# A change to a kernel

A Trainium2 kernel in raw Bass. Each change is traced through the code before it is run; then its result is given, and at the end why.

## The inputs

From the reference program:

~~~python
kernel_name = 'mk_gnn_preln_d1_gnn_r32_abf1c4'
~~~

The reference program's inputs, by name, type and shape:

~~~text
x: float32 [3125, 160]
src: int32 [53125]
dst: int32 [53125]
edge_attr_3: float32 [53125, 3]
edge_attr_64: float32 [53125, 64]
L0_gnn_W_skip0: float32 [64, 96]
L0_gnn_W_skip1: float32 [32, 32]
L0_gnn_W_nl0: float32 [64, 64]
L0_gnn_W_nl1: float32 [32, 32]
L0_gnn_W_fc1: float32 [64, 64]
L0_gnn_W_fc2: float32 [64, 224]
L0_gnn_W_out_s: float32 [96, 96]
L0_gnn_W_out_v: float32 [128, 32]
~~~

## The kernel

This version passes the check below. Parts that the changes do not touch are left out, as marked.

~~~python
from contextlib import ExitStack
import numpy as np
import concourse.bass as bass
from concourse import mybir
ALU = mybir.AluOpType
ACT = mybir.ActivationFunctionType
AXX = mybir.AxisListType.X
F32 = mybir.dt.float32
I32 = mybir.dt.int32
P = 128
N = 3125
E = 53125
S, V = 64, 32
F = S + 3 * V
FE = 64
NT = -(-N // P)
NPAD = NT * P
TILES = 416
HALF = TILES // 2
J = 4
GROUPS = TILES // J
BLOCKS = GROUPS // 2
UNROLL = 4
RING = 8
ROWS_RING = 16
GE = J * P
SO = S + V
M = SO + 3 * V
TABLE_ROWS = NPAD + P
DOT, SC, VE, CR, G_END = 0, V, V + S, V + S + 3 * V, V + S + 6 * V
E_W1, E_V, E_END = V + S, V + 2 * S, V + 2 * S + 6 * V
CHUNKS = ((0, E_W1), (E_W1, E_V + 2 * V), (E_V + 2 * V, E_END))
ROWS = tuple(b - a for a, b in CHUNKS)
Q = M
OUTS = M + V
CH = 5
EPS = 1e-5
W_FC1 = 0
W_FC2 = W_FC1 + P
W_MA = W_FC2 + 2 * S + 3 * V
W_MB = W_MA + SO
W_MC = W_MB + 3 * V
W_NS = W_MC + 3 * V
W_NV = W_NS + SO + S
W_ID = W_NV + 6 * V
W_LT = W_ID + P
W_DUMP = W_LT + P
W_END = W_DUMP + 1
NFC2 = 2 * S + 3 * V
STEPS = NT // CH
SCALES = ((0, 1), (1, 3), (3, 5))
LAST = [slice(a, min(a + n, NT)) for a, n in ((0, 5), (5, 5), (10, 5), (15, 5), (20, 3), (23, 2))]
TABLES = 3
BY_DVE = 3
ZR = 7
ZERO_RUNS = [(a, min(a + ZR, TABLE_ROWS // P)) for a in range(0, TABLE_ROWS // P, ZR)]
EARLY_GROUPS = 2
AHEAD = 7
SKEW = 3
LOOP = RING // 2
ROWS_LOOP = ROWS_RING // 2
WARM_UP = 2
PEEL = 2
TAIL = 4
PER_BLOCK = [len(range(t, 2 * J, TABLES)) for t in range(TABLES)]
DRAIN = BLOCKS - AHEAD
def table_of(b, p):
    turn = 2 * (b - DRAIN) if isinstance(b, int) and b > DRAIN else 0
    return (p + turn) % TABLES
def scattered(t, b, p):
    if isinstance(b, int) and b > DRAIN:
        return PER_BLOCK[t] * DRAIN + sum(table_of(k, q) == t for k in range(DRAIN, b + 1)
                                          for q in range(2 * J if k < b else p))
    return PER_BLOCK[t] * b + sum(q % TABLES == t for q in range(p))
def last_place(t):
    return max(p for p in range(2 * J) if table_of(BLOCKS - 1, p) == t)
ORDER = tuple(sorted(range(TABLES), key=last_place))
def tile_pairs(c):
    tt = LAST[c]
    return [slice(a, min(a + 2, tt.stop)) for a in range(tt.start, tt.stop, 2)]
PAIRED = [(c, p) for c in range(BY_DVE, len(LAST)) for p in tile_pairs(c)]
def valid(k, n):
    return not isinstance(k, int) or 0 <= k < n
def build_program(nc, x, wpack, edge_t, nodes_to, nodes_from, nodes_row, edge_vec, out):
    table = nc.dram_tensor("node_table", [NPAD, F], F32, kind="Internal").ap()
    sums = [nc.dram_tensor(f"sums_{j}", [TABLE_ROWS, M], F32, kind="Internal").ap() for j in range(TABLES)]
    with ExitStack() as ctx:
        def sb(name, shape, dt=F32):
            return ctx.enter_context(nc.sbuf_tensor(name, shape, dt))
        def ps(name, shape):
            return ctx.enter_context(nc.psum_tensor(name, shape, F32))
        def sem(name):
            return ctx.enter_context(nc.semaphore(name))
        w = sb("w", [P, W_END])
        ident = w[:, W_ID:W_ID + P]
        lower = w[:, W_LT:W_LT + P]
        x_sb = sb("x_sb", [P, NT, F])
        turn_space = sb("turn_space", [P, NT * F + NT * 2 * P])
        h_sb = turn_space[:, 0:NT * F].rearrange("p (t f) -> p t f", t=NT)
        spare = sb("spare", [P, max(NT * (S + M + 3 * V), UNROLL * J * (G_END + M))])
        node_out = spare[:, 0:NT * (S + M + 3 * V)].rearrange("p (t f) -> p t f", t=NT)
        bn = sb("bn", [P, NT, 6])
        mean_var = sb("mean_var", [P, NT, 2])
        node_std = sb("node_std", [P, 5, NT])
        eps = sb("eps", [P, 2])
        hT = turn_space[:, NT * F:].rearrange("p (t a n) -> p t a n", t=NT, a=2)
        zeros = sb("zeros", [P, ZR, M])
        rhat = sb("rhat", [P, TILES, 5])
        ef = sb("ef", [P, 2, GE])
# ... lines 110 to 113 left out
        rows_0 = sb("rows_0", [P, UNROLL, J, G_END])
# ... lines 115 to 125 left out
        before = sb("before", [P, 2, J, P])
# ... lines 127 to 132 left out
        vec = msg[:, :, :, :].rearrange("p k j f -> p (k j f)")[:, 0:3 * TILES].rearrange("p (t i) -> p t i", i=3)
        vlen = to_add_0[:, :, :, :].rearrange("p u j m -> p (u j m)")[:, 0:5 * TILES].rearrange("p (k t) -> p k t", k=5)
        hid_ps = ps("hid_ps", [P, GE])
        w_ps = [ps(f"w_ps{k}", [P, GE]) for k in range(2)]
        t_ps = [ps(f"t_ps{k}", [P, GE]) for k in range(2)]
        o_ps = [ps(f"o_ps{k}", [P, GE]) for k in range(2)]
        d_ps = ps("d_ps", [P, GE])
        w_in, vec_in = sem("w_in"), sem("vec_in")
        x_in = [sem(f"x_in{c}") for c in range(STEPS)]
        zero_set, zeroed, scaled = sem("zero_set"), sem("zeroed"), sem("scaled")
        eps_set, stats_ready, std_ready, rstd_ready, centered = (
            sem(n) for n in ("eps_set", "stats_ready", "std_ready", "rstd_ready", "centered"))
        small = sem("small")
        turned, turned_sb, projected, rows_ready, table_out, skip_out = (
            sem(n) for n in ("turned", "turned_sb", "projected", "rows_ready", "table_out", "skip_out"))
        sq_ready, len_ready, rhat_ready = (
            sem(n) for n in ("sq_ready", "len_ready", "rhat_ready"))
        features_in = [sem(f"features_in{k}") for k in range(2)]
        from_in = [sem(f"from_in{k}") for k in range(2)]
# ... lines 152 to 165 left out
        half_ready, total_ready, gate_ready, gated, out_ready, stored = (
            sem(n) for n in ("half_ready", "total_ready", "gate_ready", "gated", "out_ready", "stored"))
        x_d = x.rearrange("(p t) f -> p t f", t=NT)
        out_d = out.rearrange("(p t) f -> p t f", t=NT)
        table_d = table.rearrange("(p t) f -> p t f", t=NT)
        sums_d = [s[0:NPAD, :].rearrange("(p t) m -> p t m", t=NT) for s in sums]
        size = TABLES * CH * M
        part = [flat[:, k * size:(k + 1) * size].rearrange("p (j t m) -> p j t m", j=TABLES, t=CH)
                for flat, k in ((turn_space, 0), (turn_space, 1), (turn_space, 2), (spare, 0), (spare, 1), (spare, 2))]
        gates = to_add_0[:, :, :, :].rearrange("p u j m -> p (u j m)")[:, 0:NT * SO].rearrange("p (t s) -> p t s", s=SO)
        def landed(b, u, j):
            p = u % 2 * J + j
            t = table_of(b, p)
            return t, 16 * scattered(t, b, p + 1)
        def step_of(c):
            return slice(c * CH, (c + 1) * CH)
        block = ctx.enter_context(nc.Block())
        @block.sync
        def _(sp):
            for c in range(STEPS):
                sp.dma_start(x_sb[:, step_of(c), :], x_d[:, step_of(c), :]).then_inc(x_in[c], 16)
                if c == 0:
                    sp.dma_start(w[:], wpack).then_inc(w_in, 16)
                if c == 1:
                    sp.dma_start(vec, edge_vec).then_inc(vec_in, 16)
            sp.dma_start(to_idx[:], nodes_to).then_inc(to_in, 16)
            def load_features(b, par):
                if valid(b - 2, BLOCKS):
                    sp.wait_ge(fc1_done, b - 1)
                sp.dma_start(ef[:, par, :], edge_t[:, bass.ds(b * GE, GE)]).then_inc(features_in[par], 16)
            def load_from(b, par):
                if valid(b - 2, BLOCKS):
                    sp.wait_ge(idx_ready, 2 * b - 2)
                sp.dma_start(from_col[:, par, :], nodes_from[:, bass.ds(b * 2 * J, 2 * J)]).then_inc(from_in[par], 16)
                sp.dma_start(from_row[:, par, :],
                             nodes_row[:, bass.ds(b * 2 * GE, 2 * GE)].partition_broadcast(P)
                             ).then_inc(from_in[par], 16)
            for b in range(2):
                load_features(b, b)
            load_from(0, 0)
            sp.wait_ge(zero_set, 1)
            def clear(t, runs=ZERO_RUNS):
                for a, e in runs:
                    sp.dma_start(sums[t].rearrange("(p t) m -> p t m", p=P)[:, a:e, :],
                                 zeros[:, 0:e - a, :]).then_inc(zeroed, 16)
            clear(1)
            sp.dma_start(sums[0][NPAD:TABLE_ROWS, :], zeros[:, 0, :]).then_inc(zeroed, 16)
            for c in range(STEPS):
                sp.wait_ge(rows_ready, (c + 1) * CH)
                sp.dma_start(table_d[:, step_of(c), :], node_out[:, step_of(c), SO:SO + F]).then_inc(table_out, 16)
                clear(2, ZERO_RUNS[c:c + 1])
                sp.dma_start(sums_d[0][:, step_of(c), 0:SO], node_out[:, step_of(c), 0:SO]).then_inc(skip_out, 16)
                sp.dma_start(sums_d[0][:, step_of(c), SO:M], node_out[:, step_of(c), SO + F:]).then_inc(skip_out, 16)
            for b in range(LOOP):
                load_from(b + 1, (b + 1) % 2)
                load_features(b + 2, b % 2)
# ... lines 222 to 230 left out
            def load_sums(c, j, landed_in):
                n = LAST[c].stop - LAST[c].start
                sp.dma_start(part[c][:, j, 0:n], sums_d[j][:, LAST[c], :]).then_inc(landed_in[c], 16)
            first, second, last = ORDER
            for j in (first, second):
                sp.wait_ge(added[j], 16 * scattered(j, BLOCKS - 1, 2 * J))
                for c in range(BY_DVE):
                    load_sums(c, j, pairs_in)
            sp.wait_ge(added[last], 16 * scattered(last, BLOCKS - 1, 2 * J))
            for c in range(BY_DVE):
                load_sums(c, last, tables_in)
            for c in range(BY_DVE, len(LAST)):
                for j in ORDER:
                    load_sums(c, j, tables_in)
            for c, tt in enumerate(LAST):
                sp.wait_ge(out_ready, c + 1)
                sp.dma_start(out_d[:, tt, :], x_sb[:, tt, :]).then_inc(stored, 16)
            sp.wait_ge(stored, 16 * len(LAST))
        @block.gpsimd
        def _(pool):
            nc.gpsimd.memset(zeros[:], 0.0).then_inc(zero_set, 1)
            pool.wait_ge(vec_in, 16)
            for i in range(3):
                ins = nc.gpsimd.tensor_tensor(vlen[:, 2 + i, :], vec[:, :, i], vec[:, :, i], ALU.mult)
            ins.then_inc(sq_ready, 1)
            pool.wait_ge(sq_ready, 1)
            nc.gpsimd.tensor_tensor(vlen[:, 2, :], vlen[:, 2, :], vlen[:, 3, :], ALU.add).then_inc(sq_ready, 1)
            pool.wait_ge(sq_ready, 2)
            nc.gpsimd.tensor_tensor(vlen[:, 0, :], vlen[:, 2, :], vlen[:, 4, :], ALU.add).then_inc(sq_ready, 1)
            def gathers(b, v):
                for h in range(2):
                    if valid(b - ROWS_LOOP, BLOCKS):
                        pool.wait_ge(prod_ready, 4 * (b - ROWS_LOOP) + 2 * h + 2)
                    elif b == 0 and h == 0:
                        pool.wait_ge(table_out, 16 * STEPS)
                    elif b == UNROLL // 2 and h == 0:
                        pool.wait_ge(skip_out, 16 * 2 * STEPS)
                    for j in range(J):
                        pool.indirect_dma_start(
                            rows[2 * v + h][:, j, SC:CR], None, table,
                            bass.IndirectOffsetOnAxis(ap=to_idx[:, (2 * b + h) * J + j:(2 * b + h) * J + j + 1], axis=0),
                        ).then_inc(gathered[2 * v + h], 16)
            def scatters(b, v):
                for h in range(2):
                    pool.wait_ge(idx_ready, 2 * b + h + 1)
                    for j in range(J):
                        p = h * J + j
                        t = table_of(b, p)
                        if j % 2 == 0:
                            pool.wait_ge(sums_ready, 4 * b + 2 * h + 1 + j // 2)
                        if scattered(t, b, p) == 0:
                            pool.wait_ge(zeroed, 16 * (2 * len(ZERO_RUNS) + 1))
                        else:
                            pool.wait_ge(added[t], 16 * scattered(t, b, p))
                        pool.indirect_dma_start(
                            sums[t], bass.IndirectOffsetOnAxis(ap=add_idx[:, 2 * v + h, j:j + 1], axis=0),
                            to_add[2 * v + h][:, j, :], None, compute_op=ALU.add,
                        ).then_inc(added[t], 16)
            pool.wait_ge(to_in, 16)
            for b in range(AHEAD):
                gathers(b, b % ROWS_LOOP)
            for b in range(BLOCKS):
                if b + AHEAD < BLOCKS:
                    gathers(b + AHEAD, (b + AHEAD) % ROWS_LOOP)
                scatters(b, b % LOOP)
        @block.tensor
        def _(pe):
            pe.wait_ge(w_in, 16)
            for _ in range(WARM_UP):
                nc.tensor.matmul(d_ps[:], ident, w[:, 0:GE], start=True, stop=True)
            def turn_node(t):
                if t % CH == 0:
                    pe.wait_ge(centered, t // CH + 1)
                if t >= 2:
                    pe.wait_ge(turned_sb, t - 1)
                nc.tensor.transpose(t_ps[t % 2][0:3 * V, 0:P], h_sb[:, t, 0:3 * V], ident)
                nc.tensor.transpose(t_ps[t % 2][0:3 * V, P:2 * P], h_sb[:, t, S:F], ident).then_inc(turned, 1)
            def project_node(t):
                op = (o_ps + w_ps)[t % 4]
                pe.wait_ge(turned_sb, t + 1)
                if t >= 4:
                    pe.wait_ge(rows_ready, t - 3)
                nc.tensor.matmul(op[:, 0:SO + S], hT[0:S, t, 0, :], w[0:S, W_NS:W_NS + SO + S],
                                 start=True, stop=False, skip_group_check=True)
                nc.tensor.matmul(op[:, SO + S:SO + S + 6 * V], hT[0:3 * V, t, 1, :], w[0:3 * V, W_NV:W_NV + 6 * V],
                                 start=False, stop=True, skip_group_check=True).then_inc(projected, 1)
            turn_node(0)
            for t in range(NT):
                if t + 1 < NT:
                    turn_node(t + 1)
                project_node(t)
            def fc1(b, par, i):
                if not valid(b, BLOCKS):
                    return
                pe.wait_ge(features_in[par], 16 * (i + 1))
                if valid(b - 1, BLOCKS):
                    pe.wait_ge(hid_ready, b)
                nc.tensor.matmul(hid_ps[:], w[:, W_FC1:W_FC1 + P], ef[:, par, :],
                                 start=True, stop=True).then_inc(fc1_done, 1)
            def fc2(g, u, b):
                if not valid(g, GROUPS):
                    return
                par, h = u // 2, u % 2
                if h == 0:
                    pe.wait_ge(hid_ready, b + 1)
                if isinstance(g, int) and g == 0:
                    pe.wait_ge(rows_ready, NT)
                if valid(g - 1, GROUPS):
                    pe.wait_ge(prod_ready, 2 * g)
                for q in range(2):
                    cols = slice((2 * h + q) * P, (2 * h + q + 1) * P)
                    for m in range(2):
# ... lines 343 to 346 left out
                        if q == 1:
                            ins.then_inc(fc2_done, 1)
            def turn(g, u, c):
                if not valid(g, GROUPS):
                    return
                if c == 0:
                    pe.wait_ge(prod_ready, 2 * g + 2)
                if valid(g - 1, GROUPS) or c == 2:
                    pe.wait_ge(pT_ready, 3 * g + c - 1)
# ... lines 356 to 409 left out
            for k, (c, tt) in enumerate(PAIRED):
                n, a = tt.stop - tt.start, tt.start - LAST[c].start
                if a == 0:
                    pe.wait_ge(tables_in[c], 16 * TABLES)
                for j in range(TABLES):
                    ins = nc.tensor.matmul((w_ps + t_ps + o_ps)[k][:, 0:n * M], ident,
                                           part[c][:, j, a:a + n, :].rearrange("p t m -> p (t m)"),
                                           start=(j == 0), stop=(j == TABLES - 1), skip_group_check=True)
                ins.then_inc(pair_summed, 1)
        @block.scalar
        def _(act):
            act.wait_ge(eps_set, 1)
            nc.scalar.activation(eps[:, 1:2], eps[:, 0:1], ACT.Sqrt)
            def deviation(n):
                first, end = SCALES[n]
                tt = slice(first * CH, end * CH)
                act.wait_ge(stats_ready, end)
                nc.scalar.activation(node_std[:, 0, tt], mean_var[:, tt, 1], ACT.Sqrt,
                                     bias=eps[:, 0:1]).then_inc(std_ready, 1)
            def copy_node(t):
                act.wait_ge(turned, t + 1)
                nc.scalar.activation(hT[0:3 * V, t, :, :],
                                     t_ps[t % 2][0:3 * V, 0:2 * P].rearrange("p (a b) -> p a b", a=2),
                                     ACT.Copy).then_inc(turned_sb, 1)
            def copy_products(t):
                act.wait_ge(projected, t + 1)
                nc.scalar.activation(node_out[:, t, :], (o_ps + w_ps)[t % 4][:, 0:SO + S + 6 * V], ACT.Copy,
                                     scale=node_std[:, 1, t:t + 1]).then_inc(rows_ready, 1)
            deviation(0)
            for t in range(NT + 1):
                if t < NT:
                    copy_node(t)
                if t == NT // 2:
                    act.wait_ge(sq_ready, 3)
                    nc.scalar.activation(vlen[:, 1, :], vlen[:, 0, :], ACT.Sqrt).then_inc(len_ready, 1)
                for n, (first, end) in enumerate(SCALES):
                    if n > 0 and t == first * CH - 1:
                        deviation(n)
                    if t == first * CH + 1:
                        act.wait_ge(rstd_ready, n + 1)
                if t >= 1:
                    copy_products(t - 1)
            def hidden(b, par):
                if not valid(b, BLOCKS):
                    return
                act.wait_ge(fc1_done, b + 1)
                if valid(b - 2, BLOCKS):
                    act.wait_ge(fc2_done, 4 * b - 4)
                nc.scalar.activation(hid[:, par, :], hid_ps[:], ACT.Relu).then_inc(hid_ready, 1)
            def copy_turned(g, u, c):
                if not valid(g, GROUPS):
                    return
                act.wait_ge(prod_turned, 3 * g + c + 1)
                if valid(g - 2, GROUPS):
                    act.wait_ge(out_done, 2 * g - 2)
                nc.scalar.activation(pT[c][u % 2][:], t_ps[(3 * u + c) % 2][0:ROWS[c], :],
                                     ACT.Copy).then_inc(pT_ready, 1)
# ... lines 467 to 507 left out
            def gate(c, tt):
                nc.scalar.activation(gates[:, tt, :], part[c][:, 0, 0:tt.stop - tt.start, 0:SO],
                                     ACT.Sigmoid).then_inc(gate_ready, 1)
# ... lines 511 to 513 left out
            for k, (c, tt) in enumerate(PAIRED):
                n, a = tt.stop - tt.start, tt.start - LAST[c].start
                act.wait_ge(pair_summed, k + 1)
                nc.scalar.activation(part[c][:, 0, a:a + n, :].rearrange("p t m -> p (t m)"),
                                     (w_ps + t_ps + o_ps)[k][:, 0:n * M], ACT.Copy).then_inc(pair_copied, 1)
                if tt.stop == LAST[c].stop:
                    act.wait_ge(pair_copied, k + 1)
                    gate(c, LAST[c])
        @block.vector
        def _(dve):
            nc.vector.memset(eps[:, 0:1], EPS).then_inc(eps_set, 1)
            def statistics(c):
                dve.wait_ge(x_in[c], 16)
                for t in range(c * CH, (c + 1) * CH):
                    ins = nc.vector.bn_stats(bn[:, t, :], x_sb[:, t, :])
                ins.then_inc(small, 1)
                dve.wait_ge(small, small_at(1))
                for t in range(c * CH, (c + 1) * CH):
                    ins = nc.vector.bn_aggr(mean_var[:, t, :], bn[:, t, :])
                ins.then_inc(stats_ready, 1)
            count = [0]
            def small_at(n):
                count[0] += n
                return count[0]
            def refined(root, square, inv, t0, add):
                nc.vector.reciprocal(inv, root).then_inc(small, 1)
                dve.wait_ge(small, small_at(1))
                nc.vector.scalar_tensor_tensor(t0, square, add, inv, ALU.add, ALU.mult).then_inc(small, 1)
                dve.wait_ge(small, small_at(1))
                nc.vector.tensor_tensor(t0, t0, inv, ALU.mult).then_inc(small, 1)
                dve.wait_ge(small, small_at(1))
                nc.vector.tensor_scalar(t0, t0, -0.5, 1.5, ALU.mult, ALU.add).then_inc(small, 1)
                dve.wait_ge(small, small_at(1))
                return nc.vector.tensor_tensor(inv, inv, t0, ALU.mult)
            def center(c):
                dve.wait_ge(stats_ready, c + 1)
                for t in range(c * CH, (c + 1) * CH):
                    ins = nc.vector.tensor_scalar(h_sb[:, t, :], x_sb[:, t, :], mean_var[:, t, 0:1], 0.0,
                                                  ALU.subtract, ALU.max)
                ins.then_inc(centered, 1)
            def inverse(n):
                dve.wait_ge(std_ready, n + 1)
                tt = slice(SCALES[n][0] * CH, SCALES[n][1] * CH)
                refined(node_std[:, 0, tt], mean_var[:, tt, 1], node_std[:, 1, tt], node_std[:, 3, tt],
                        EPS).then_inc(rstd_ready, 1)
            for c in range(STEPS):
                statistics(c)
                center(c)
                for n, (first, end) in enumerate(SCALES):
                    if c + 1 == end:
                        inverse(n)
            dve.wait_ge(len_ready, 1)
            refined(vlen[:, 1, :], vlen[:, 0, :], vlen[:, 3, :], vlen[:, 2, :], 0.0).then_inc(small, 1)
            dve.wait_ge(small, small_at(1))
            for a, n in ((0, 3), (3, 2)):
                ins = nc.vector.tensor_tensor(rhat[:, :, a:a + n], vec[:, :, 0:n],
                                              vlen[:, 3, :].unsqueeze(2).broadcast_to([P, TILES, n]), ALU.mult)
            ins.then_inc(rhat_ready, 1)
            dve.wait_ge(w_in, 16)
            for r0 in range(0, P, V):
                for wc, n, scale in ((W_MA, SO, 1.0), (W_MB, 3 * V, 3 ** 0.5 if r0 < S else 1.0),
                                     (W_MC, 3 * V, 1.0 if r0 < V else 1.5 ** 0.5)):
                    if wc == W_MA and r0 >= SO:
                        continue
                    ins = nc.vector.tensor_scalar(w[r0:r0 + V, wc:wc + n], w[r0:r0 + V, wc:wc + n],
                                                  scale / 32.0, None, ALU.mult)
            ins.then_inc(scaled, 1)
            dve.wait_ge(scaled, 1)
            dve.wait_ge(rhat_ready, 1)
            def vecs(ap, n):
                return ap.rearrange("p j (i k) -> p j i k", i=n)
            def unit(g, a, n):
                return rhat[:, bass.ds(g * J, J), a:a + n].unsqueeze(3).broadcast_to([P, J, n, V])
            def cross_products(g, u, i):
                if not valid(g, GROUPS):
                    return
                dve.wait_ge(gathered[u], 16 * J * (i + 1))
                if valid(g - 1, GROUPS):
                    dve.wait_ge(crossed, g)
                for dst, i0, n, v0, r0 in ((0, 0, 2, 1, 2), (0, 2, 1, 0, 1), (1, 0, 1, 2, 1), (1, 1, 2, 0, 2),
                                           (2, 0, 3, 0, 0)):
                    ins = nc.vector.tensor_tensor(
                        vecs(crs[:, dst, :, i0 * V:(i0 + n) * V], n),
                        vecs(rows[u][:, :, VE + v0 * V:VE + (v0 + n) * V], n),
                        unit(g, r0, n), ALU.mult)
                ins.then_inc(products, 1)
            def cross_sums(g, u):
                if not valid(g, GROUPS):
                    return
                dve.wait_ge(products, g + 1)
                nc.vector.tensor_tensor(rows[u][:, :, CR:G_END], crs[:, 0], crs[:, 1], ALU.subtract)
                nc.vector.tensor_reduce(rows[u][:, :, DOT:SC], crs[:, 2].rearrange("p j (i k) -> p j k i", i=3),
                                        AXX, ALU.add).then_inc(crossed, 1)
# ... lines 607 to 642 left out
            def same_nodes(g, u, i):
                if not valid(g, GROUPS):
                    return
                par, h, k = u // 2 % 2, u % 2, u % 2
                dve.wait_ge(from_in[par], 32 * (2 * i + u // 4 + 1))
                if valid(g - 2, GROUPS):
                    dve.wait_ge(summed, 2 * g - 2)
                    dve.wait_ge(idx_ready, g - 1)
                for j in range(J):
                    row = from_row[:, par, (h * J + j) * P:(h * J + j + 1) * P]
                    col = from_col[:, par, h * J + j:h * J + j + 1]
                    nc.vector.tensor_scalar(same[:, k, j, :], row, col, None, ALU.is_equal)
                    nc.vector.scalar_tensor_tensor(before[:, k, j, :], row, col, lower, ALU.is_equal, ALU.mult,
                                                   accum_out=key[:, 0, k, j:j + 1])
                nc.vector.tensor_scalar(key[:, 1, k, :], from_col[:, par, h * J:(h + 1) * J], -1.0,
                                        w[:, W_DUMP:W_DUMP + 1], ALU.mult, ALU.add).then_inc(same_ready, 1)
            def repeats(g, u):
                if not valid(g, GROUPS):
                    return
                k = u % 2
                dve.wait_ge(same_ready, g + 1)
                nc.vector.scalar_tensor_tensor(key[:, 2, k, :], key[:, 0, k, :], 0.5, key[:, 1, k, :],
                                               ALU.is_gt, ALU.mult).then_inc(repeats_ready, 1)
            def rows_to_add(g, u, b):
                if not valid(g, GROUPS):
                    return
                par, h, k = u // 2 % 2, u % 2, u % 2
                dve.wait_ge(repeats_ready, g + 1)
                if valid(g - RING, GROUPS):
                    for j in range(J - TABLES, J):
                        t, n = landed(b - LOOP, u, j)
                        dve.wait_ge(added[t], n)
                nc.vector.tensor_tensor(add_idx[:, u, :], key[:, 2, k, :], from_col[:, par, h * J:(h + 1) * J],
                                        ALU.add).then_inc(idx_ready, 1)
# ... lines 677 to 696 left out
                same_nodes(g, g, 0)
                repeats(g, g)
                rows_to_add(g, g, g // 2)
            cross_products(0, 0, 0)
            cross_sums(0, 0)
            for u in range(ROWS_RING + SKEW):
                step(0, u)
# ... lines 704 to 706 left out
            for u in range(SKEW, GROUPS % ROWS_RING + TAIL - 2):
                step(GROUPS // ROWS_RING, u)
            def pair_total(c, tt):
                a, b, _ = ORDER
                pc = part[c][:, :, 0:tt.stop - tt.start]
                dve.wait_ge(pairs_in[c], 16 * 2)
                nc.vector.tensor_tensor(pc[:, a], pc[:, a], pc[:, b], ALU.add).then_inc(half_ready, 1)
            def total(c, tt):
                a, _, last = ORDER
                pc = part[c][:, :, 0:tt.stop - tt.start]
                dve.wait_ge(half_ready, c + 1)
                dve.wait_ge(tables_in[c], 16)
                nc.vector.tensor_tensor(pc[:, 0], pc[:, a], pc[:, last], ALU.add).then_inc(total_ready, 1)
            def finish(c, tt):
                n = tt.stop - tt.start
                pc, gt, xt = part[c][:, 0, 0:n], gates[:, tt, :], x_sb[:, tt, :]
                dve.wait_ge(gate_ready, c + 1)
                nc.vector.tensor_tensor(pc[:, :, 0:S], pc[:, :, 0:S], gt[:, :, 0:S], ALU.mult)
                vm = pc[:, :, SO:M].rearrange("p t (i k) -> p t i k", i=3)
                nc.vector.tensor_tensor(vm, vm, gt[:, :, S:SO].unsqueeze(2).broadcast_to([P, n, 3, V]),
                                        ALU.mult).then_inc(gated, 1)
                dve.wait_ge(gated, c + 1)
                nc.vector.tensor_tensor(xt[:, :, 0:S], xt[:, :, 0:S], pc[:, :, 0:S], ALU.add)
                xv = xt[:, :, S:F].rearrange("p t (k i) -> p t i k", i=3)
                nc.vector.tensor_tensor(xv[:, :, 0:2], xv[:, :, 0:2], vm[:, :, 1:3], ALU.add)
                nc.vector.tensor_tensor(xv[:, :, 2], xv[:, :, 2], vm[:, :, 0], ALU.add).then_inc(out_ready, 1)
            for c in range(BY_DVE):
                pair_total(c, LAST[c])
            for c, tt in enumerate(LAST):
# ... lines 736 to 740 left out
def pack_weights(skip0, skip1, nl0, nl1, fc1, fc2, out_s, out_v):
    w = np.zeros((P, W_END), np.float32)
    def put(r, c, a):
        w[r:r + a.shape[0], c:c + a.shape[1]] = a
    for h in range(2):
        put(FE * h, W_FC1 + FE * h, fc1)
        c = W_FC2
        w0, w1, w2, w3, w4 = fc2[:, 0:64], fc2[:, 64:128], fc2[:, 128:160], fc2[:, 160:192], fc2[:, 192:224]
        for a in (w3, w0, w1, w2, w4):
            put(FE * h, c, a)
            c += a.shape[1]
    put(0, W_MA, out_s[S:])
    put(V, W_MA, out_s[:S])
    put(0, W_MB + 2 * V, out_v[0:S])
    put(S, W_MB, out_v[S:S + V])
    put(S + V, W_MB + V, out_v[S:S + V])
    put(0, W_MC, out_v[S:S + V])
    for i in range(3):
        put(V + i * V, W_MC + (i + 1) % 3 * V, out_v[S + V:])
        w[i:3 * V:3, W_NV + i * V:W_NV + (i + 1) * V] = nl1
        w[i:3 * V:3, W_NV + (3 + (i + 1) % 3) * V:W_NV + (4 + (i + 1) % 3) * V] = skip1
    put(0, W_NS, skip0)
    put(0, W_NS + SO, nl0)
    put(0, W_ID, np.eye(P, dtype=np.float32))
    put(0, W_LT, np.tril(np.ones((P, P), np.float32), -1))
    w[:, W_DUMP] = NPAD + np.arange(P)
    return w
def kernel(x, src, dst, edge_attr_3, edge_attr_64, L0_gnn_W_skip0, L0_gnn_W_skip1, L0_gnn_W_nl0, L0_gnn_W_nl1,
           L0_gnn_W_fc1, L0_gnn_W_fc2, L0_gnn_W_out_s, L0_gnn_W_out_v):
    import concourse.bacc as bacc
    from concourse.bass_utils import run_bass_kernel_spmd
    def padded(a, n, fill=0):
        a = np.asarray(a)
        rest = np.full((n - a.shape[0],) + a.shape[1:], fill, a.dtype)
        return np.concatenate([a, rest])
    def in_blocks(a):
        tiles = padded(a, TILES * P, 1 if a.ndim == 2 else 0).reshape(2, BLOCKS, 2, J // 2, P, -1)
        return np.ascontiguousarray(tiles.transpose(1, 2, 0, 3, 4, 5)).reshape(TILES, P, -1)
    src, dst = np.asarray(src), np.asarray(dst)
    ea = np.asarray(edge_attr_3)
    ef = padded(edge_attr_64, TILES * P).reshape(2, HALF * P, FE).transpose(0, 2, 1).reshape(2 * FE, HALF * P)
    arrays = {
        "x": padded(x, NPAD),
        "wpack": pack_weights(*(np.asarray(a) for a in (
            L0_gnn_W_skip0, L0_gnn_W_skip1, L0_gnn_W_nl0, L0_gnn_W_nl1, L0_gnn_W_fc1, L0_gnn_W_fc2,
            L0_gnn_W_out_s, L0_gnn_W_out_v))),
# ... lines 787 to 793 left out
    aps = {n: nc.dram_tensor(n, a.shape, mybir.dt.from_np(a.dtype), kind="ExternalInput").ap()
           for n, a in arrays.items()}
    out = nc.dram_tensor("out", (NPAD, F), F32, kind="ExternalOutput").ap()
# ... lines 797 to 800 left out
~~~

## The check

Each version is built for the chip and then run in the instruction-level simulator with its race detector on. The run must end, and the outputs must be finite and agree with the reference within bounds. A version can fail by a data race, a semaphore race, a deadlock, NaN or inf, wrong values, a read of memory that it has not written, or a refusal by the build. The simulator fills memory that was never written with NaN and refuses most reads of bytes that still belong to an earlier tile.

## Change 1, to the kernel above

~~~diff
--- before.py
+++ after.py
@@ -35,20 +35,25 @@
 OUTS = M + V
 CH = 5
 EPS = 1e-5
-W_FC1 = 0
+W_ID = 0
+W_NA = W_ID + P
+W_NC = W_NA + SO + 6 * V + S - 2 * V
+W_NC_LAST = W_NC + 4 * 2 * V
+W_FC1 = W_NC_LAST + 2 * V
 W_FC2 = W_FC1 + P
 W_MA = W_FC2 + 2 * S + 3 * V
 W_MB = W_MA + SO
 W_MC = W_MB + 3 * V
-W_NS = W_MC + 3 * V
-W_NV = W_NS + SO + S
-W_ID = W_NV + 6 * V
-W_LT = W_ID + P
+W_LT = W_MC + 3 * V
 W_DUMP = W_LT + P
 W_END = W_DUMP + 1
+NA = W_NC - W_NA
+NODE_SKIP, NODE_ROWS = 2 * V, 2 * V + SO
 NFC2 = 2 * S + 3 * V
-STEPS = NT // CH
-SCALES = ((0, 1), (1, 3), (3, 5))
+QUADS = [slice(a, min(a + 4, NT)) for a in range(0, NT, 4)]
+STEPS = len(QUADS) - 1
+NODE_STEPS = QUADS[:-2] + [slice(QUADS[-2].start, NT)]
+SCALES = ((0, 1), (1, 2), (2, 4), (4, 6))
 LAST = [slice(a, min(a + n, NT)) for a, n in ((0, 5), (5, 5), (10, 5), (15, 5), (20, 3), (23, 2))]
 TABLES = 3
 BY_DVE = 3
@@ -96,14 +101,16 @@
         lower = w[:, W_LT:W_LT + P]
         x_sb = sb("x_sb", [P, NT, F])
         turn_space = sb("turn_space", [P, NT * F + NT * 2 * P])
-        h_sb = turn_space[:, 0:NT * F].rearrange("p (t f) -> p t f", t=NT)
+        h_quads = [turn_space[:, tt.start * F:tt.stop * F].rearrange("p (f t) -> p f t", t=tt.stop - tt.start)
+                   for tt in QUADS]
         spare = sb("spare", [P, max(NT * (S + M + 3 * V), UNROLL * J * (G_END + M))])
         node_out = spare[:, 0:NT * (S + M + 3 * V)].rearrange("p (t f) -> p t f", t=NT)
         bn = sb("bn", [P, NT, 6])
         mean_var = sb("mean_var", [P, NT, 2])
         node_std = sb("node_std", [P, 5, NT])
         eps = sb("eps", [P, 2])
-        hT = turn_space[:, NT * F:].rearrange("p (t a n) -> p t a n", t=NT, a=2)
+        hT = turn_space[:, NT * F:NT * (F + P)].rearrange("p (t n) -> p t n", t=NT)
+        hT_3 = turn_space[:, NT * (F + P):NT * (F + P) + len(QUADS) * P].rearrange("p (q n) -> p q n", n=P)
         zeros = sb("zeros", [P, ZR, M])
         rhat = sb("rhat", [P, TILES, 5])
         ef = sb("ef", [P, 2, GE])
@@ -137,7 +144,7 @@
         t_ps = [ps(f"t_ps{k}", [P, GE]) for k in range(2)]
         o_ps = [ps(f"o_ps{k}", [P, GE]) for k in range(2)]
         d_ps = ps("d_ps", [P, GE])
-        w_in, vec_in = sem("w_in"), sem("vec_in")
+        w_in, w_rest_in, vec_in = sem("w_in"), sem("w_rest_in"), sem("vec_in")
         x_in = [sem(f"x_in{c}") for c in range(STEPS)]
         zero_set, zeroed, scaled = sem("zero_set"), sem("zeroed"), sem("scaled")
         eps_set, stats_ready, std_ready, rstd_ready, centered = (
@@ -145,6 +152,7 @@
         small = sem("small")
         turned, turned_sb, projected, rows_ready, table_out, skip_out = (
             sem(n) for n in ("turned", "turned_sb", "projected", "rows_ready", "table_out", "skip_out"))
+        thirds_done, thirds_ready = sem("thirds_done"), sem("thirds_ready")
         sq_ready, len_ready, rhat_ready = (
             sem(n) for n in ("sq_ready", "len_ready", "rhat_ready"))
         features_in = [sem(f"features_in{k}") for k in range(2)]
@@ -177,17 +185,17 @@
             p = u % 2 * J + j
             t = table_of(b, p)
             return t, 16 * scattered(t, b, p + 1)
-        def step_of(c):
-            return slice(c * CH, (c + 1) * CH)
+        out_sb = rows_0[:, :, :, :].rearrange("p u j f -> p (u j f)")[:, 0:NT * F].rearrange("p (t f) -> p t f", t=NT)
         block = ctx.enter_context(nc.Block())
         @block.sync
         def _(sp):
             for c in range(STEPS):
-                sp.dma_start(x_sb[:, step_of(c), :], x_d[:, step_of(c), :]).then_inc(x_in[c], 16)
+                sp.dma_start(x_sb[:, NODE_STEPS[c], :], x_d[:, NODE_STEPS[c], :]).then_inc(x_in[c], 16)
                 if c == 0:
-                    sp.dma_start(w[:], wpack).then_inc(w_in, 16)
-                if c == 1:
+                    sp.dma_start(w[:, 0:W_FC1], wpack[:, 0:W_FC1]).then_inc(w_in, 16)
+                if c == 2:
                     sp.dma_start(vec, edge_vec).then_inc(vec_in, 16)
+            sp.dma_start(w[:, W_FC1:W_END], wpack[:, W_FC1:W_END]).then_inc(w_rest_in, 16)
             sp.dma_start(to_idx[:], nodes_to).then_inc(to_in, 16)
             def load_features(b, par):
                 if valid(b - 2, BLOCKS):
@@ -210,12 +218,13 @@
                                  zeros[:, 0:e - a, :]).then_inc(zeroed, 16)
             clear(1)
             sp.dma_start(sums[0][NPAD:TABLE_ROWS, :], zeros[:, 0, :]).then_inc(zeroed, 16)
-            for c in range(STEPS):
-                sp.wait_ge(rows_ready, (c + 1) * CH)
-                sp.dma_start(table_d[:, step_of(c), :], node_out[:, step_of(c), SO:SO + F]).then_inc(table_out, 16)
+            for c, tt in enumerate(NODE_STEPS):
+                sp.wait_ge(rows_ready, tt.stop)
+                sp.wait_ge(thirds_ready, c + 1 if c + 1 < STEPS else len(QUADS))
+                sp.dma_start(table_d[:, tt, :], node_out[:, tt, NODE_ROWS:NODE_ROWS + F]).then_inc(table_out, 16)
                 clear(2, ZERO_RUNS[c:c + 1])
-                sp.dma_start(sums_d[0][:, step_of(c), 0:SO], node_out[:, step_of(c), 0:SO]).then_inc(skip_out, 16)
-                sp.dma_start(sums_d[0][:, step_of(c), SO:M], node_out[:, step_of(c), SO + F:]).then_inc(skip_out, 16)
+            for to, at, n in ((0, NODE_SKIP, SO), (SO + V, 0, 2 * V), (SO, NODE_ROWS + F, V)):
+                sp.dma_start(sums_d[0][:, :, to:to + n], node_out[:, :, at:at + n]).then_inc(skip_out, 16)
             for b in range(LOOP):
                 load_from(b + 1, (b + 1) % 2)
                 load_features(b + 2, b % 2)
@@ -244,12 +253,13 @@
                     load_sums(c, j, tables_in)
             for c, tt in enumerate(LAST):
                 sp.wait_ge(out_ready, c + 1)
-                sp.dma_start(out_d[:, tt, :], x_sb[:, tt, :]).then_inc(stored, 16)
+                sp.dma_start(out_d[:, tt, :], out_sb[:, tt, :]).then_inc(stored, 16)
             sp.wait_ge(stored, 16 * len(LAST))
         @block.gpsimd
         def _(pool):
             nc.gpsimd.memset(zeros[:], 0.0).then_inc(zero_set, 1)
             pool.wait_ge(vec_in, 16)
+            pool.wait_ge(centered, STEPS)
             for i in range(3):
                 ins = nc.gpsimd.tensor_tensor(vlen[:, 2 + i, :], vec[:, :, i], vec[:, :, i], ALU.mult)
             ins.then_inc(sq_ready, 1)
@@ -264,7 +274,7 @@
                     elif b == 0 and h == 0:
                         pool.wait_ge(table_out, 16 * STEPS)
                     elif b == UNROLL // 2 and h == 0:
-                        pool.wait_ge(skip_out, 16 * 2 * STEPS)
+                        pool.wait_ge(skip_out, 16 * 3)
                     for j in range(J):
                         pool.indirect_dma_start(
                             rows[2 * v + h][:, j, SC:CR], None, table,
@@ -295,30 +305,43 @@
                 scatters(b, b % LOOP)
         @block.tensor
         def _(pe):
+            pe.wait_ge(x_in[0], 16)
+            for _ in range(WARM_UP):
+                nc.tensor.matmul(d_ps[:], x_sb[:, 0, 0:P],
+                                 x_sb[:, 0:4, :].rearrange("p t f -> p (t f)")[:, 0:GE], start=True, stop=True)
             pe.wait_ge(w_in, 16)
-            for _ in range(WARM_UP):
-                nc.tensor.matmul(d_ps[:], ident, w[:, 0:GE], start=True, stop=True)
-            def turn_node(t):
-                if t % CH == 0:
-                    pe.wait_ge(centered, t // CH + 1)
-                if t >= 2:
-                    pe.wait_ge(turned_sb, t - 1)
-                nc.tensor.transpose(t_ps[t % 2][0:3 * V, 0:P], h_sb[:, t, 0:3 * V], ident)
-                nc.tensor.transpose(t_ps[t % 2][0:3 * V, P:2 * P], h_sb[:, t, S:F], ident).then_inc(turned, 1)
+            def turn_quad(q):
+                tt = QUADS[q]
+                n = tt.stop - tt.start
+                pe.wait_ge(centered, min(q, STEPS - 1) + 1)
+                if q >= 2:
+                    pe.wait_ge(turned_sb, q - 1)
+                for k in range(n):
+                    nc.tensor.transpose(t_ps[q % 2][:, k * P:(k + 1) * P], h_quads[q][:, 0:P, k], ident)
+                nc.tensor.transpose(hid_ps[0:n * V, q % 2 * P:(q % 2 + 1) * P],
+                                    h_quads[q][:, P:F, :].rearrange("p f t -> p (f t)"), ident).then_inc(turned, 1)
             def project_node(t):
-                op = (o_ps + w_ps)[t % 4]
-                pe.wait_ge(turned_sb, t + 1)
+                pe.wait_ge(turned_sb, t // 4 + 1)
                 if t >= 4:
                     pe.wait_ge(rows_ready, t - 3)
-                nc.tensor.matmul(op[:, 0:SO + S], hT[0:S, t, 0, :], w[0:S, W_NS:W_NS + SO + S],
-                                 start=True, stop=False, skip_group_check=True)
-                nc.tensor.matmul(op[:, SO + S:SO + S + 6 * V], hT[0:3 * V, t, 1, :], w[0:3 * V, W_NV:W_NV + 6 * V],
-                                 start=False, stop=True, skip_group_check=True).then_inc(projected, 1)
-            turn_node(0)
-            for t in range(NT):
-                if t + 1 < NT:
-                    turn_node(t + 1)
-                project_node(t)
+                nc.tensor.matmul((o_ps + w_ps)[t % 4][:, 0:NA], hT[:, t, :], w[:, W_NA:W_NA + NA],
+                                 start=True, stop=True).then_inc(projected, 1)
+            def project_thirds(q):
+                n = QUADS[q].stop - QUADS[q].start
+                wc = W_NC if n == 4 else W_NC_LAST
+                if q >= 2:
+                    pe.wait_ge(thirds_ready, q - 1)
+                at = q % 2 * 4 * 2 * V
+                nc.tensor.matmul(d_ps[:, at:at + n * 2 * V], hT_3[0:n * V, q, :], w[0:n * V, wc:wc + n * 2 * V],
+                                 start=True, stop=True, skip_group_check=True).then_inc(thirds_done, 1)
+            turn_quad(0)
+            for q, tt in enumerate(QUADS):
+                for t in range(tt.start, tt.stop):
+                    if t % 4 == 2:
+                        turn_quad(q + 1)
+                    project_node(t)
+                project_thirds(q)
+            pe.wait_ge(w_rest_in, 16)
             def fc1(b, par, i):
                 if not valid(b, BLOCKS):
                     return
@@ -335,6 +358,7 @@
                     pe.wait_ge(hid_ready, b + 1)
                 if isinstance(g, int) and g == 0:
                     pe.wait_ge(rows_ready, NT)
+                    pe.wait_ge(thirds_ready, len(QUADS))
                 if valid(g - 1, GROUPS):
                     pe.wait_ge(prod_ready, 2 * g)
                 for q in range(2):
@@ -422,33 +446,35 @@
             nc.scalar.activation(eps[:, 1:2], eps[:, 0:1], ACT.Sqrt)
             def deviation(n):
                 first, end = SCALES[n]
-                tt = slice(first * CH, end * CH)
+                tt = slice(NODE_STEPS[first].start, NODE_STEPS[end - 1].stop)
                 act.wait_ge(stats_ready, end)
                 nc.scalar.activation(node_std[:, 0, tt], mean_var[:, tt, 1], ACT.Sqrt,
                                      bias=eps[:, 0:1]).then_inc(std_ready, 1)
-            def copy_node(t):
-                act.wait_ge(turned, t + 1)
-                nc.scalar.activation(hT[0:3 * V, t, :, :],
-                                     t_ps[t % 2][0:3 * V, 0:2 * P].rearrange("p (a b) -> p a b", a=2),
+            def copy_quad(q):
+                tt = QUADS[q]
+                n = tt.stop - tt.start
+                act.wait_ge(turned, q + 1)
+                nc.scalar.activation(hT[:, tt, :], t_ps[q % 2][:, 0:n * P].rearrange("p (t n) -> p t n", n=P), ACT.Copy)
+                nc.scalar.activation(hT_3[0:n * V, q, :], hid_ps[0:n * V, q % 2 * P:(q % 2 + 1) * P],
                                      ACT.Copy).then_inc(turned_sb, 1)
             def copy_products(t):
                 act.wait_ge(projected, t + 1)
-                nc.scalar.activation(node_out[:, t, :], (o_ps + w_ps)[t % 4][:, 0:SO + S + 6 * V], ACT.Copy,
+                nc.scalar.activation(node_out[:, t, 0:NA], (o_ps + w_ps)[t % 4][:, 0:NA], ACT.Copy,
                                      scale=node_std[:, 1, t:t + 1]).then_inc(rows_ready, 1)
             deviation(0)
-            for t in range(NT + 1):
-                if t < NT:
-                    copy_node(t)
-                if t == NT // 2:
-                    act.wait_ge(sq_ready, 3)
-                    nc.scalar.activation(vlen[:, 1, :], vlen[:, 0, :], ACT.Sqrt).then_inc(len_ready, 1)
+            copy_quad(0)
+            for q, tt in enumerate(QUADS):
                 for n, (first, end) in enumerate(SCALES):
-                    if n > 0 and t == first * CH - 1:
-                        deviation(n)
-                    if t == first * CH + 1:
+                    if q == first and q < STEPS:
+                        if n > 0:
+                            deviation(n)
                         act.wait_ge(rstd_ready, n + 1)
-                if t >= 1:
-                    copy_products(t - 1)
+                for t in range(tt.start, tt.stop):
+                    if t % 4 == 2 and q + 1 < len(QUADS):
+                        copy_quad(q + 1)
+                    copy_products(t)
+            act.wait_ge(sq_ready, 3)
+            nc.scalar.activation(vlen[:, 1, :], vlen[:, 0, :], ACT.Sqrt).then_inc(len_ready, 1)
             def hidden(b, par):
                 if not valid(b, BLOCKS):
                     return
@@ -524,11 +550,11 @@
             nc.vector.memset(eps[:, 0:1], EPS).then_inc(eps_set, 1)
             def statistics(c):
                 dve.wait_ge(x_in[c], 16)
-                for t in range(c * CH, (c + 1) * CH):
+                for t in range(NODE_STEPS[c].start, NODE_STEPS[c].stop):
                     ins = nc.vector.bn_stats(bn[:, t, :], x_sb[:, t, :])
                 ins.then_inc(small, 1)
                 dve.wait_ge(small, small_at(1))
-                for t in range(c * CH, (c + 1) * CH):
+                for t in range(NODE_STEPS[c].start, NODE_STEPS[c].stop):
                     ins = nc.vector.bn_aggr(mean_var[:, t, :], bn[:, t, :])
                 ins.then_inc(stats_ready, 1)
             count = [0]
@@ -547,29 +573,37 @@
                 return nc.vector.tensor_tensor(inv, inv, t0, ALU.mult)
             def center(c):
                 dve.wait_ge(stats_ready, c + 1)
-                for t in range(c * CH, (c + 1) * CH):
-                    ins = nc.vector.tensor_scalar(h_sb[:, t, :], x_sb[:, t, :], mean_var[:, t, 0:1], 0.0,
+                for t in range(NODE_STEPS[c].start, NODE_STEPS[c].stop):
+                    ins = nc.vector.tensor_scalar(h_quads[t // 4][:, :, t % 4], x_sb[:, t, :], mean_var[:, t, 0:1], 0.0,
                                                   ALU.subtract, ALU.max)
                 ins.then_inc(centered, 1)
             def inverse(n):
                 dve.wait_ge(std_ready, n + 1)
-                tt = slice(SCALES[n][0] * CH, SCALES[n][1] * CH)
+                tt = slice(NODE_STEPS[SCALES[n][0]].start, NODE_STEPS[SCALES[n][1] - 1].stop)
                 refined(node_std[:, 0, tt], mean_var[:, tt, 1], node_std[:, 1, tt], node_std[:, 3, tt],
                         EPS).then_inc(rstd_ready, 1)
+            def thirds(q):
+                tt = QUADS[q]
+                n = tt.stop - tt.start
+                for k, (first, end) in enumerate(SCALES):
+                    if first <= min(q, STEPS - 1) < end:
+                        dve.wait_ge(rstd_ready, k + 1)
+                dve.wait_ge(thirds_done, q + 1)
+                at = q % 2 * 4 * 2 * V
+                nc.vector.tensor_tensor(
+                    node_out[:, tt, NA:], d_ps[:, at:at + n * 2 * V].rearrange("p (t f) -> p t f", t=n),
+                    node_std[:, 1, tt].unsqueeze(2).broadcast_to([P, n, 2 * V]), ALU.mult).then_inc(thirds_ready, 1)
             for c in range(STEPS):
                 statistics(c)
                 center(c)
                 for n, (first, end) in enumerate(SCALES):
                     if c + 1 == end:
                         inverse(n)
-            dve.wait_ge(len_ready, 1)
-            refined(vlen[:, 1, :], vlen[:, 0, :], vlen[:, 3, :], vlen[:, 2, :], 0.0).then_inc(small, 1)
-            dve.wait_ge(small, small_at(1))
-            for a, n in ((0, 3), (3, 2)):
-                ins = nc.vector.tensor_tensor(rhat[:, :, a:a + n], vec[:, :, 0:n],
-                                              vlen[:, 3, :].unsqueeze(2).broadcast_to([P, TILES, n]), ALU.mult)
-            ins.then_inc(rhat_ready, 1)
-            dve.wait_ge(w_in, 16)
+                if c >= 3:
+                    thirds(c - 3)
+            for q in range(STEPS - 3, len(QUADS)):
+                thirds(q)
+            dve.wait_ge(w_rest_in, 16)
             for r0 in range(0, P, V):
                 for wc, n, scale in ((W_MA, SO, 1.0), (W_MB, 3 * V, 3 ** 0.5 if r0 < S else 1.0),
                                      (W_MC, 3 * V, 1.0 if r0 < V else 1.5 ** 0.5)):
@@ -579,7 +613,15 @@
                                                   scale / 32.0, None, ALU.mult)
             ins.then_inc(scaled, 1)
             dve.wait_ge(scaled, 1)
-            dve.wait_ge(rhat_ready, 1)
+            def vector_lengths():
+                dve.wait_ge(len_ready, 1)
+                refined(vlen[:, 1, :], vlen[:, 0, :], vlen[:, 3, :], vlen[:, 2, :], 0.0).then_inc(small, 1)
+                dve.wait_ge(small, small_at(1))
+                for a, n in ((0, 3), (3, 2)):
+                    ins = nc.vector.tensor_tensor(rhat[:, :, a:a + n], vec[:, :, 0:n],
+                                                  vlen[:, 3, :].unsqueeze(2).broadcast_to([P, TILES, n]), ALU.mult)
+                ins.then_inc(rhat_ready, 1)
+                dve.wait_ge(rhat_ready, 1)
             def vecs(ap, n):
                 return ap.rearrange("p j (i k) -> p j i k", i=n)
             def unit(g, a, n):
@@ -697,6 +739,7 @@
                 same_nodes(g, g, 0)
                 repeats(g, g)
                 rows_to_add(g, g, g // 2)
+            vector_lengths()
             cross_products(0, 0, 0)
             cross_sums(0, 0)
             for u in range(ROWS_RING + SKEW):
@@ -719,17 +762,18 @@
                 nc.vector.tensor_tensor(pc[:, 0], pc[:, a], pc[:, last], ALU.add).then_inc(total_ready, 1)
             def finish(c, tt):
                 n = tt.stop - tt.start
-                pc, gt, xt = part[c][:, 0, 0:n], gates[:, tt, :], x_sb[:, tt, :]
+                pc, gt, xt, ot = part[c][:, 0, 0:n], gates[:, tt, :], x_sb[:, tt, :], out_sb[:, tt, :]
                 dve.wait_ge(gate_ready, c + 1)
                 nc.vector.tensor_tensor(pc[:, :, 0:S], pc[:, :, 0:S], gt[:, :, 0:S], ALU.mult)
                 vm = pc[:, :, SO:M].rearrange("p t (i k) -> p t i k", i=3)
                 nc.vector.tensor_tensor(vm, vm, gt[:, :, S:SO].unsqueeze(2).broadcast_to([P, n, 3, V]),
                                         ALU.mult).then_inc(gated, 1)
                 dve.wait_ge(gated, c + 1)
-                nc.vector.tensor_tensor(xt[:, :, 0:S], xt[:, :, 0:S], pc[:, :, 0:S], ALU.add)
-                xv = xt[:, :, S:F].rearrange("p t (k i) -> p t i k", i=3)
-                nc.vector.tensor_tensor(xv[:, :, 0:2], xv[:, :, 0:2], vm[:, :, 1:3], ALU.add)
-                nc.vector.tensor_tensor(xv[:, :, 2], xv[:, :, 2], vm[:, :, 0], ALU.add).then_inc(out_ready, 1)
+                nc.vector.tensor_tensor(ot[:, :, 0:S], xt[:, :, 0:S], pc[:, :, 0:S], ALU.add)
+                xv = xt[:, :, S:F].rearrange("p t (i k) -> p t i k", i=3)
+                ov = ot[:, :, S:F].rearrange("p t (k i) -> p t i k", i=3)
+                nc.vector.tensor_tensor(ov[:, :, 0:2], xv[:, :, 0:2], vm[:, :, 1:3], ALU.add)
+                nc.vector.tensor_tensor(ov[:, :, 2], xv[:, :, 2], vm[:, :, 0], ALU.add).then_inc(out_ready, 1)
             for c in range(BY_DVE):
                 pair_total(c, LAST[c])
             for c, tt in enumerate(LAST):
@@ -757,10 +801,16 @@
     put(0, W_MC, out_v[S:S + V])
     for i in range(3):
         put(V + i * V, W_MC + (i + 1) % 3 * V, out_v[S + V:])
-        w[i:3 * V:3, W_NV + i * V:W_NV + (i + 1) * V] = nl1
-        w[i:3 * V:3, W_NV + (3 + (i + 1) % 3) * V:W_NV + (4 + (i + 1) % 3) * V] = skip1
-    put(0, W_NS, skip0)
-    put(0, W_NS + SO, nl0)
+    put(0, W_NA + NODE_SKIP, skip0)
+    put(0, W_NA + NODE_ROWS, nl0)
+    for i in range(2):
+        put(S + i * V, W_NA + i * V, skip1)
+        put(S + i * V, W_NA + NODE_ROWS + S + i * V, nl1)
+    for t in range(4):
+        w[t::4, W_NC + t * 2 * V:W_NC + t * 2 * V + V] = nl1
+        w[t::4, W_NC + t * 2 * V + V:W_NC + (t + 1) * 2 * V] = skip1
+    w[0:V, W_NC_LAST:W_NC_LAST + V] = nl1
+    w[0:V, W_NC_LAST + V:W_NC_LAST + 2 * V] = skip1
     put(0, W_ID, np.eye(P, dtype=np.float32))
     put(0, W_LT, np.tril(np.ones((P, P), np.float32), -1))
     w[:, W_DUMP] = NPAD + np.arange(P)
@@ -779,8 +829,9 @@
     src, dst = np.asarray(src), np.asarray(dst)
     ea = np.asarray(edge_attr_3)
     ef = padded(edge_attr_64, TILES * P).reshape(2, HALF * P, FE).transpose(0, 2, 1).reshape(2 * FE, HALF * P)
+    by_component = np.concatenate([np.arange(S), S + np.arange(3 * V).reshape(V, 3).T.reshape(-1)])
     arrays = {
-        "x": padded(x, NPAD),
+        "x": np.ascontiguousarray(padded(x, NPAD)[:, by_component]),
         "wpack": pack_weights(*(np.asarray(a) for a in (
             L0_gnn_W_skip0, L0_gnn_W_skip1, L0_gnn_W_nl0, L0_gnn_W_nl1, L0_gnn_W_fc1, L0_gnn_W_fc2,
             L0_gnn_W_out_s, L0_gnn_W_out_v))),
~~~

### Trace

1. Hunks in order.
- Constants: `w` is repacked with W_ID=0, W_NA=128, NA=288, W_NC=416, W_NC_LAST=672, W_FC1=736. QUADS has 7 entries (six of 4 tiles, then 24:25), STEPS=6, NODE_STEPS[5]=20:25, and SCALES has four entries.
- `h_quads`, `hT`, `hT_3`: new views of `turn_space`.
- New semaphores `w_rest_in`, `thirds_done`, `thirds_ready`.
- `out_sb`: a view of `rows_0`.
- SP: `w` loads in two DMAs; table stores go by NODE_STEPS; three whole `skip_out` DMAs; the output leaves from `out_sb`.
- Pool: waits on `centered`>=6 and `skip_out`>=48.
- PE: warm-up from `x_sb` into `d_ps`; `turn_quad` (`t_ps`, `hid_ps`), `project_node`, `project_thirds` (`d_ps`); `fc2` gets another wait.
- ACT: `copy_quad`, a narrower `copy_products`, the `vlen` Sqrt moved last.
- DVE: `center` writes `h_quads`; new `thirds`; `vector_lengths` moved later; `finish` writes `out_sb`.
- Host: weight packing, and `x` reordered by component.

2. Shapes and space. `turn_space` has 25·160+25·256=10400 columns. `hT` spans 4000:7200 and `hT_3` spans 7200:8096, both inside. A `node_out` row is 64+192+96=352 = NA+2V. `out_sb` needs 4000 columns and `rows_0` has 4·4·288=4608. `w` grows from 1345 to 1505 columns, 640 bytes per partition. The SBUF total cannot be formed from the printed lines. Each PSUM tensor is [128, 512] fp32, one full bank. So both halves of `hid_ps` lie in one bank, and both halves of `d_ps` lie in one bank.

3. Does the layout give the right values? Row columns: 0:64 hold skip1 for components 0 and 1, 64:160 skip0, 160:224 nl0, 224:288 nl1 for components 0 and 1, 288:320 nl1 of component 2, 320:352 skip1 of component 2. The table takes 160:320. In the old packing, component i of skip1 landed in slot (i+1)%3. The new DMAs put columns 0:64 at SO+V and columns 320:352 at SO, which agrees. The third transpose has rows f·4+t, matched by `w[t::4, ...]`. Quad 6 has n=1 and uses W_NC_LAST rows 0:32. The values line up.

4. Counts. SP issues `clear(1)` (4 runs), one dump DMA, and `clear(2, ZERO_RUNS[c:c+1])`, which is non-empty for c=0..3. That gives 9 DMAs, matching 16·(2·4+1). `table_out` reaches 16·6 and `skip_out` reaches 16·3. `turned` reaches 7: `turn_quad(0)`, then t=2, 6, …, 22 give q+1=1..6, and t=24 has remainder 0. ACT's `copy_quad` follows the same pattern. All counts are met.

5. Can the node phase deadlock? DVE order: c=0: stats, center, inverse(0). c=1: inverse(1). c=3: inverse(2), thirds(0). c=4: thirds(1). c=5: inverse(3), thirds(2). Then thirds(3..6).
- inverse(1) needs deviation(1), issued at ACT q=1 after `copy_quad(1)` and products 0..3. These need `centered`>=2 and `rstd_ready`>=1, both already given.
- inverse(2) needs ACT q=2, hence `copy_quad(2)` with `centered`>=3, which is given, and PE past `project_thirds(0)`, which has no thirds wait.
- inverse(3) needs ACT q=4, hence products 12..15 and `copy_quad(4)`. PE must pass `project_thirds(2)`, which waits `thirds_ready`>=1, given at c=3, and `centered`>=5, which is given.
No cycle forms here.

6. `d_ps`: PE writes against DVE reads. The write is `matmul(d_ps[:, at:at + n * 2 * V], ...)` with `at = q % 2 * 256`, guarded by `if q >= 2: pe.wait_ge(thirds_ready, q - 1)`. The read in `thirds(q)` waits on `thirds_done`>=q+1.
- q=0 writes 0:256, and thirds(0) reads 0:256.
- q=1 writes 256:512 with no `thirds_ready` wait.
- q=2 waits `thirds_ready`>=1 and writes 0:256, while thirds(1) reads 256:512.
- q=6 waits >=5 and writes 0:64, while thirds(5) may still be reading.

Is `project_thirds(1)` ordered against thirds(0) by any other wait? Before it, PE has waited `centered`>=3 (`turn_quad(2)` at t=6), `turned_sb`>=2 and `rows_ready`>=4. `centered`=3 comes from center(2), which precedes thirds(0) on DVE. ACT's increments up to that point rest on `rstd_ready`>=2, also earlier than thirds(0). In the other direction, thirds(0) waits only on `thirds_done`>=1 and `rstd_ready`. It follows inverse(2), which waits `std_ready`>=3. deviation(2) follows `copy_products(7)`, which waited `projected`>=8. That covers `project_node(7)` but not the later `project_thirds(1)`. Nothing orders the pair. Both touch all 128 partitions of one bank. The Trainium skill, "PSUM — Partial Sum Buffer", states that two engines on one bank and quadrant collide even at disjoint columns, and that guarding must go by bank and not by address. This is an unordered bank conflict.

7. `hid_ps`: PE transposes against ACT copies. `turn_quad(q)` writes `hid_ps[0:n*V, q%2*P:(q%2+1)*P]` after `if q >= 2: pe.wait_ge(turned_sb, q - 1)`. `copy_quad(q)` reads the same half and then increments `turned_sb`. Does `turn_quad(1)` overlap `copy_quad(0)`? It is issued at t=2, after `project_node(0)` waited `turned_sb`>=1. For a middle trip, `turn_quad(3)` at t=10 follows `project_node(8)`, which waited `turned_sb`>=3 and so covers `copy_quad(2)`. `turn_quad(6)` at t=22 follows `project_node(20)`, with `turned_sb`>=6. The line `pe.wait_ge(turned_sb, t // 4 + 1)` closes it. `fc1` later writes `hid_ps` after `project_node(24)` waited `turned_sb`>=7.

8. `project_node(t)` writes bank t%4 after `rows_ready`>=t−3, so `copy_products(t-4)` is done. `t_ps[q%2]` is covered by the same `turned_sb` waits as in step 7. `project_thirds(q)` reads `hT_3[q]` after `project_node(4q)` waited `turned_sb`>=q+1.

9. First reads. The warm-up reads `x_sb[:, 0:4]` after `x_in[0]`, which covers tiles 0:4, and it writes `d_ps` before any DVE reader exists. `ident`, W_NA and W_NC lie below 736 and are covered by `w_in`. The rest of `w` is read on PE and DVE after `w_rest_in`. ACT reads `node_std[:, 1]` for tile 24 after `rstd_ready`>=4, waited at q=4 (tiles 16:25). SP reads `node_out` after both `rows_ready` and `thirds_ready`, and c=5 waits for 25 and 7.

10. Moved accesses. `vector_lengths` now runs after the early `rows_to_add`. `vec` aliases `msg` and `vlen` aliases `to_add_0`. The lines that write those buffers in the edge phase are left out. `out_sb` overwrites `rows_0` in `finish`, behind `gate_ready`, whose chain passes through left-out lines. The next user of `d_ps` in the edge phase is also left out. None of these is judged.

11. Weighing. Layout, counts and wait chains close on printed lines. The `d_ps` pair in step 6 lacks an ordering on every schedule: `project_thirds(q+1)` writes one half of the bank while `thirds(q)` may read the other, first at q=0 and again through q=5. The bytes are disjoint, so the finding rests on the bank rule for PSUM. It occurs in the node phase, before any of the unseen edge-phase accesses. The forecast is a data race reported as a PSUM bank conflict on `d_ps`.

Verdict before the run: it fails with a data race (chance of passing: 17 in 100).

### Result

The version failed with a data race.

~~~text
PsumBankConflict: PSUM bank conflict (core 0): DVE READ(d_ps) and the earlier PE WRITE(d_ps) both use PSUM bank 7, partitions 0-31, and nothing orders them: the earlier instruction is PE instruction #27 and engine DVE is only synchronized with PE instructions through #26.
Prior Instruction I-3639 :  PE Matmult out=[dt.float32@d_ps_set+256:[[512, 128], [1, 256]]] in=[dt.float32@w_set+416:[[1505, 128], [1, 256]], dt.float32@turn_space_set+7328:[[10400, 128], [1, 128]]] start_tensor_calc=True stop_tensor_calc=True tile_size=(128, 128) tile_position=(0, 0)  update:S[thirds_done]++1
Current Instruction I-5671 : DVE TensorTensor wait:S[thirds_done]>=1 out=[dt.float32@spare_set+288:[[8800, 128], [352, 4], [1, 64]]] in=[dt.float32@d_ps_set:[[512, 128], [1, 256]], dt.float32@node_std_set+25:[[125, 128], [1, 4], [0, 64]]] op=AluOpType.mult  update:S[thirds_ready]++1
~~~

## Trying a fix

Step 6 found this: the message's PE write to d_ps+256 is project_thirds(1), and its DVE read of columns 0:256, waiting thirds_done>=1, is thirds(0). Bank 7 needs one owner at a time, so each projection must wait for the previous quad's scaling.

~~~diff
--- before.py
+++ after.py
@@ -330,6 +330,6 @@
                 n = QUADS[q].stop - QUADS[q].start
                 wc = W_NC if n == 4 else W_NC_LAST
-                if q >= 2:
-                    pe.wait_ge(thirds_ready, q - 1)
+                if q >= 1:
+                    pe.wait_ge(thirds_ready, q)
                 at = q % 2 * 4 * 2 * V
                 nc.tensor.matmul(d_ps[:, at:at + n * 2 * V], hT_3[0:n * V, q, :], w[0:n * V, wc:wc + n * 2 * V],
~~~

Every d_ps projection now follows the preceding DVE read. The new risk is deadlock. thirds(0) needs inverse(2), which ACT reaches after products 0..7 and copy_quad(2); PE issues their inputs before project_thirds(1). thirds(2) needs inverse(3), whose products 0..15 and copy_quad(4) likewise precede project_thirds(3). No cycle forms and the counts stay unchanged. A second fault among the aliases behind left-out lines remains possible. Chance of passing: 80 in 100.

The patched version passed the check.

The patched version passed. The run confirms that ordering the one bank removes the conflict, without a deadlock in the simulator; no chip ran it. The patch cures the fault. It gives up the overlap of `project_thirds(q+1)` with `thirds(q)`, though both column halves remain. One correction: "inverse(2), which ACT reaches after products 0..7" misplaces it, since `inverse(2)` runs on DVE and ACT reaches `deviation(2)` there.

## Why change 1 failed

The Trainium skill, "PSUM — Partial Sum Buffer", gives the rule: two engines must not touch one bank and quadrant at once, even at disjoint columns. Before the change, the printed node phase wrote `d_ps` only in PE's warm-up, and no DVE read stood beside it.

A chip would be harmed whenever the two accesses overlap, since that page reports `PSUM_COLLISION`, status 1004 and mostly wrong reads (not run).

The trace in hindsight. Step 6 decided it, including the link that stops at `project_node(7)`.

Step 2 is false in "`w` grows from 1345 to 1505 columns, 640 bytes": the old `W_END` is 1249, so the growth is 256 columns, 1024 bytes.

Step 6 is false in "rest on `rstd_ready`>=2": `turned_sb`=2 and `rows_ready`=4 come after ACT's wait for `rstd_ready`>=1 only. The finding stands.

Step 10 left `vec`, `vlen`, `out_sb` and the next user of `d_ps` open because the lines were left out. The patched version keeps those accesses and the layout of step 3, and its pass settles them for the simulator only.

To carry over. When a change double-buffers a matmul output in two column halves of one PSUM tensor, check whether the accesses to the halves share a 2 KiB bank and a 32-partition quadrant. If they do, each write needs an order against the other engine's read of the other half, not only against the last read of its own columns.
